# A change to a kernel

A Trainium2 kernel in raw Bass. Each change is traced through the code before it is run; then its result is given, and at the end why.

## The inputs

From the reference program:

~~~python
kernel_name = 'mk_adj_resnorm_d4_adj_r2_f97d93'
~~~

The reference program's inputs, by name, type and shape:

~~~text
x: float32 [64, 128, 64]
adj: float32 [64, 128, 128]
nodemask: bool [64, 128]
L0_gnn_W_pre: float32 [128, 64]
L0_gnn_b_pre: float32 [64]
L0_gnn_W_post: float32 [832, 64]
L0_gnn_b_post: float32 [64]
L1_gnn_weight: float32 [64, 64]
L1_gnn_bias: float32 [64]
L2_gnn_W1: float32 [64, 128]
L2_gnn_b1: float32 [128]
L2_gnn_W2: float32 [128, 64]
L2_gnn_b2: float32 [64]
~~~

## The kernel

This version passes the check below. Parts that the changes do not touch are left out, as marked.

~~~python
from contextlib import ExitStack
import numpy as np
import concourse.bass as bass
from concourse import mybir
ALU = mybir.AluOpType
ACT = mybir.ActivationFunctionType
AX = mybir.AxisListType
F32 = mybir.dt.float32
BF16 = mybir.dt.bfloat16
I32 = mybir.dt.int32
U8 = mybir.dt.uint8
B, N, D, H = 64, 128, 64, 128
G = 8
NG = B // G
PAIRS = G // 2
C = G * D
LN_EPS = 1e-5
PNA_EPS = 1e-5
AVG_D_LOG = 4.86
DILATE_ABOVE = 10.0
TAUS = (0.25, 0.5, 0.75)
QUANTILE_WEIGHTS = (0.25, 0.5, 0.25)
NEG_BIG = 1.0e9
EMPTY = 2.0 ** 30
# ... lines 25 to 27 left out
MEMBER = 128.0
CAP0 = (128, 128, 128, 128, 96, 72, 48, 32, 16, 16, 16, 16, 16)
CAP2 = (128, 128, 128, 128, 96, 72, 48, 32, 16, 16, 16)
K0, K2 = len(CAP0), len(CAP2)
OFF0 = [sum(CAP0[:k]) for k in range(K0)]
# ... lines 33 to 35 left out
KR0 = (K0 + 1) * G
STEPS2 = K2 + 2
RANKS = int(np.ceil(max(TAUS) * (K2 - 1))) + 1
INV, RATIO, AMP, ATT, RDEN, MASK, RDEN1 = range(7)
NF = 7
ROWW = 3 * NF + 1
# ... lines 42 to 64 left out
    for number, layer in enumerate(layers):
        for a, b, _, high in layer:
# ... lines 67 to 71 left out
        for a, b, _, high in layer:
# ... lines 73 to 85 left out
ORDER = """
# ... lines 87 to 95 left out
    g2:0@0 e2:0@0 g2:1@0 e2:1@0 g2:2@0 e2:2@0 g2:3@0 e2:3@0
    c2@-1 c2e@-1 c3@-1 z2@-1 n2q@-1 n2d@-1 n2r@-1 n2x@-1 xr@-1 c6@-1 z3@-1 n3q@-1 n3d@-1 n3r@-1 n3x@-1 sc@-1
    lc@2 lr@2 lx@1
# ... lines 99 to 108 stand in the diff
        def sb(name, shape, dt=F32):
            return ctx.enter_context(nc.sbuf_tensor(name, shape, dt))
        def sem(name):
            return ctx.enter_context(nc.semaphore(name))
        PG = [ctx.enter_context(nc.psum_tensor(f"ring{k}", [128, 512], F32)) for k in range(2)]
        PT = ctx.enter_context(nc.psum_tensor("relab", [128, 1024], F32))
        PQ = ctx.enter_context(nc.psum_tensor("pna", [128, 1024], F32))
        PZ = ctx.enter_context(nc.psum_tensor("rest", [128, 1024], F32))
# ... lines 117 to 119 left out
        full128 = sb("full128", [128, 128], BF16)
        onesb = sb("onesb", [128, 512], BF16)
        row0 = sb("row0", [128, 128], BF16)
        row0e = sb("row0e", [128, 128], BF16)
        nege = sb("nege", [128, D], BF16)
        tie = sb("tie", [128, 512], BF16)
        tie8 = sb("tie8", [128, G], BF16)
        place = sb("place", [128, N])
        thr = sb("thr", [128, K0 + 1, G])
        rows3 = sb("rows3", [128, 128], BF16)
        rowsel = sb("rowsel", [KR0, G, 128], BF16)
        pcol = sb("pcol", [KR0, W0], BF16)
        cap0 = sb("cap0", [KR0, 1])
        colsel = sb("colsel", [128, 2, 32], BF16)
        step_at = sb("step_at", [32, 1])
# ... lines 135 to 141 stand in the diff
        not_member = sb("not_member", [128, 1])
        base = sb("base", [128, B])
        weights = sb("weights", [128, wpack.shape[1]])
        bdx = sb("bdx", [128, 2, 3 * D])
        bdw = sb("bdw", [128, 2, D])
# ... lines 147 to 153 stand in the diff
        mask8 = sb("mask8", [128, B], U8)
        maskb = sb("maskb", [128, B], BF16)
        deg = sb("deg", [128, B])
        rows = sb("rows", [128, NF, B])
        rowlo = sb("rowlo", [128, NF, B])
        rowsb = sb("rowsb", [128, B, ROWW], BF16)
        rtmp = sb("rtmp", [128, 2, B])
        raw = weights[:, 0:9 * D].rearrange("p (k d) -> p k d", k=9)
        bdqp = weights[:, 9 * D:9 * D + 256]
        wat = weights[:, 9 * D + 256:9 * D + 384]
# ... lines 164 to 173 left out
        P = sb("P", [128, G, N])
# ... lines 175 to 179 left out
        nkS = sb("nkS", [KR0, NG])
# ... lines 181 to 192 left out
        ovs = sb("ovs", [32, PAIRS, N])
        hot = sb("hot", [128, G, W0], BF16)
        emp = sb("emp", [KR0, W0], BF16)
# ... lines 196 to 205 left out
        rp = sb("rp", [128, G, D])
        wv = sb("wv", [128, G, D])
        m4 = sb("m4", [128, G, 2, D])
        ys = sb("ys", [128, G // 2, 2, D])
        yy = sb("yy", [128, G // 2, D])
# ... lines 211 to 222 left out
        xr = sb("xr", [128, G, D])
        xo = sb("xo", [128, G, D])
        excess = sb("excess", [128, 4])
# ... lines 226 to 244 left out
        made = sem("made")
        logs_in, logs, rows_in, rows_ok = (sem(n) for n in ("logs_in", "logs", "rows_in", "rows_ok"))
        wdve, vps, wok = sem("wdve"), sem("vps"), sem("wok")
# ... lines 248 to 258 left out
        def before(eng, name, t, back=1, per=1, k=None):
            if t.fast and t.n >= back:
                eng.wait_ge(s[name], (t.n - back) * per + (per if k is None else k))
        def flat(ap):
            return ap.rearrange("p g d -> p (g d)")
        def bank(ps, k):
            return ps[:, k * 512:(k + 1) * 512]
        def parse(order):
            parsed = []
            for entry in order.split():
                name, lag = entry.split("@")
# ... lines 270 to 284 stand in the diff
                for j in range(2 if kind != "w" else 1):
                    at = 2 * k + j if kind != "w" else k
# ... lines 287 to 289 left out
        noted = dict(g0=count_fill("g0", 2 * G, "slot0"), g2=count_fill("g2", 2 * PAIRS, "slot2"),
                     wr=count_fill("w", RANKS, "weighed"))
# ... lines 292 to 304 left out
        CHUNK = 16
# ... lines 306 to 308 left out
        FIRST, OTHERS = slice(0, CHUNK), slice(CHUNK, B)
        def sync_fast(sp):
            part = sync_steps(sp)
# ... lines 312 to 324 left out
            sp.wait_ge(stored, 16 * B)
        def tensor_steps(pe):
# ... lines 327 to 333 left out
            def kc(t):
                pe.wait_ge(s["cm"], given(t))
                before(pe, "sgnT", t)
                new(PT[:, 0:G], identb[:, :], tie8[:, :])
                for g in range(G):
                    last = add(PT[:, g:g + 1], Cm[:, g, :], full128[:, 0:1])
# ... lines 340 to 345 stand in the diff
                last.then_inc(s["kb_ps"], 1)
            def yr(t):
                pe.wait_ge(s["P"], given(t))
# ... lines 349 to 352 left out
            def ap(t):
                pe.wait_ge(s["ysb"], given(t))
                for g in range(G):
                    last = new(cols(PT, g), P[:, g, :], Ysb[:, g, :])
                last.then_inc(s["ap_ps"], 1)
            def sm(t, b=0):
# ... lines 359 to 364 stand in the diff
                else:
                    pe.wait_ge(s["gt"], given(t))
# ... lines 367 to 379 left out
            def p1(t):
# ... lines 381 to 390 left out
            def va(t):
# ... lines 392 to 397 left out
                            add(PT[:, g * N + 32 * b:g * N + 32 * b + 32], Pb[:, g, :], dts[:, b, g, :])
                            last = add(PT[32 * b:32 * b + 32, g * N:(g + 1) * N], dts[:, b, g, :], Pb[:, g, :])
# ... lines 400 to 405 stand in the diff
                for a in range(2):
                    last = mm(PT[0:32, 0:512], colsel[:, a, :], validT[:, a:G:2, :], start=a == 0, stop=a == 1)
# ... lines 408 to 411 left out
            def xt(t):
                pe.wait_ge(s["P"], given(t))
                pe.wait_ge(xn_in, 16 * given(t))
                before(pe, "zf", t, 1, 2)
                for g in range(G):
                    a, c = g % 2, g // 2
                    last = new(PQ[64 * a:64 * a + 64, c * N:(c + 1) * N], xn[:, g, :], P[:, g, :])
# ... lines 419 to 424 stand in the diff
                        last = add(cols(PQ, c, 256), xT[:, c, :], bdqp)
                last.then_inc(s["qp_ps"], 1)
            def ss(t):
# ... lines 428 to 432 left out
            def mt(t):
# ... lines 434 to 438 left out
                last.then_inc(s["mT_ps"], 1)
            def g0(t, g):
# ... lines 441 to 446 stand in the diff
                        pe.wait_ge(s[last[0]], last[1])
                    new(PG[which][:, 0:hi - lo], rowsel[:, g, :], emp[:, lo:hi])
                    pe.wait_ge(s["hot0"], given(t, K0, slots_in))
# ... lines 450 to 453 left out
            def yl(t, h):
                pe.wait_ge(s["mTs"], given(t))
                pe.wait_ge(s["mx"], given(t))
                if h:
                    pe.wait_ge(s["zf"], given(t, 2, h))
# ... lines 459 to 466 left out
            def b1(t):
# ... lines 468 to 474 left out
            def b2(t):
# ... lines 476 to 480 left out
            def b3(t):
# ... lines 482 to 485 left out
            def g2(t, c):
                if c == 0:
                    pe.wait_ge(s["parts2"], given(t))
                for j, (lo, hi, slots_in) in enumerate(((0, SPLIT2, 3), (SPLIT2, W2, K2))):
# ... lines 490 to 494 left out
                    pe.wait_ge(s["hot2"], given(t, K2, slots_in))
                    for a in range(2):
                        add(ps[64 * a:64 * a + 64, 0:hi - lo], nege[:, :], hot[:, 2 * c + a, lo:hi])
                    for part in range(3):
                        for a in range(2):
                            done = add(ps[64 * a:64 * a + 64, 0:hi - lo], parts2[:, 2 * c + a, part, :],
                                       hot[:, 2 * c + a, lo:hi])
# ... lines 502 to 507 stand in the diff
                new(PG[which][:, 0:PAIRS * CAP2[r]], delta[:, r, :, :].rearrange("p a d -> p (a d)"),
                    sgnT[t.n % KEEP][:, :, 0:CAP2[r]]).then_inc(s["w_ps"], 1)
            def c2(t):
                ahead = min(t.n + 1, NG - 1) if t.fast else t.n
                pe.wait_ge(s["xT2"], ahead + 1)
                pe.wait_ge(s["z1"], ahead + 1)
# ... lines 514 to 517 left out
            def c3(t):
# ... lines 519 to 523 left out
            def c6(t):
# ... lines 525 to 528 left out
            def general0(t):
                pe.wait_ge(s["parts0"], given(t))
                with pe.Fori(0, N) as m:
                    pe.wait_ge(s["pick"], t.g * (2 * N) + m + 1)
                    for h in range(2):
                        new(PG[h][:, :], row0e[:, :], onesb[:, :])
                        for g in range(4 * h, 4 * h + 4):
                            at, src = cols(PG[h], g % 4), hot[:, g, 0:N]
# ... lines 537 to 561 left out
            return dict(kc=kc, kb=kb, yr=yr, ap=ap, sm=sm, p1=p1, dt=dt, va=va, p2=p2, cr=cr, xt=xt, qp=qp, ss=ss, mt=mt,
                        g0=g0, yl=yl, b1=b1, b2=b2, b3=b3, g2=g2, wr=wr, c2=c2, c3=c3, c6=c6,
# ... lines 564 to 574 stand in the diff
            A = nc.scalar.activation
            def rank(t):
# ... lines 577 to 583 left out
                last.then_inc(s["rank"], 1)
            def ysb(t):
                act.wait_ge(s["y_ps"], given(t))
                act.wait_ge(s["cm"], given(t))
                A(flat(Ysb[:, :, :]), PT[:, :], ACT.Copy).then_inc(s["ysb"], 1)
            def adj(t):
                act.wait_ge(s["ap_ps"], given(t))
                before(act, "z3_ps", t, KEEP)
                A(flat(adjP[t.n % KEEP][:, :, :]), PT[:, :], ACT.Copy).then_inc(s["adjP"], 1)
            def kn(t, b=0):
# ... lines 594 to 596 left out
                A(keyN[:, :, :], PT[:, 512:772].rearrange("p (k n) -> p k n", k=2)[:, :, 0:N], ACT.Relu,
                  bias=not_member[:, 0:1]).then_inc(s["keyN"], 1)
                A(dcol[:, :, :], PT[:, 640:770 + 130].rearrange("p (k n) -> p k n", k=2)[:, :, 0:2],
                  ACT.Copy).then_inc(s["dcol"], 1)
            def k1(t):
# ... lines 602 to 604 left out
            def dtc(t, b=0):
# ... lines 606 to 692 left out
            def n2q(t):
                before(act, "rd3", t)
                square(t, sqB, zB, ("z2", given(t)), "sq2")
            def n2r(t):
                root(t, stB, "rd2", "sd2")
            def n3q(t):
                square(t, sqB, zB, ("z3", given(t)), "sq3")
            def n3r(t):
                root(t, stB, "rd3", "sd3")
            def b1e(t):
                act.wait_ge(s["ax_ps"], given(t))
                before(act, "z1_ps", t)
                A(flat(AxT[:, :, :]), PZ[:, 0:512], ACT.Copy).then_inc(s["AxT"], 1)
            def b3e(t):
                act.wait_ge(s["xT2_ps"], given(t))
                before(act, "hT_ps", t, 2)
                A(flat(x2T[t.n % 2][:, :, :]), PZ[:, 0:512], ACT.Copy).then_inc(s["xT2"], 1)
            def xh(t):
                act.wait_ge(s["x2"], given(t))
                before(act, "g2_ps", t, 1, 2 * PAIRS)
                A(parts2[:, :, 0, :], x2[t.n % 2][:, :, :], ACT.Copy).then_inc(s["xh"], 1)
            def c2e(t):
# ... lines 715 to 718 left out
            return dict(rank=rank, ysb=ysb, adj=adj, kn=kn, k1=k1, dtc=dtc, vt=vt, k2=k2, sg=sg, xs=xs, qo=qo, ac=ac,
                        sd=sd, mts=mts, e0=e0, e2=e2, n0q=n0q, n0r=n0r, n1q=n1q, n1r=n1r, n2q=n2q, n2r=n2r, n3q=n3q,
                        n3r=n3r, b1e=b1e, b3e=b3e, xh=xh, c2e=c2e)
        def scalar_fast(act):
            part = scalar_steps(act)
# ... lines 724 to 732 stand in the diff
            def own(ins):
                count[0] += 1
# ... lines 735 to 770 stand in the diff
                V.memset(biasb[:, :, :], 0.0)
                V.memset(bdx[:, :, :], 0.0)
# ... lines 773 to 824 stand in the diff
                at = [rowsb[:, graphs, k * NF:(k + 1) * NF] for k in range(3)]
                src, low = (x[:, :, graphs].rearrange("p f b -> p b f") for x in (rows, rowlo))
                own(V.tensor_copy(at[0], src))
                own(V.tensor_tensor(low, src, at[0], ALU.subtract))
                own(V.tensor_copy(at[1], low))
                own(V.tensor_tensor(low, low, at[1], ALU.subtract))
                own(V.tensor_copy(at[2], low))
                pool.sem_inc(rows_ok, 1)
# ... lines 833 to 839 left out
            def pb(t):
                pool.wait_ge(s["P"], given(t))
                before(pool, "va_ps", t)
                V.tensor_copy(flat(Pb[:, :, :]), flat(P[:, :, :])).then_inc(s["Pb"], 1)
            def se(t):
                pool.wait_ge(s["p1_ps"], given(t))
                V.affine_select(out=selfT[:, :, :], in_=maskP[:, :, :], compare_op=ALU.not_equal, fill=1.0, base=0,
                                pattern=[[0, G], [-1, N]], channel_multiplier=1).then_inc(s["selfT"], 1)
            def sk(t, b=0):
# ... lines 849 to 873 left out
            def we(t):
# ... lines 875 to 878 left out
                V.tensor_tensor(wv[:, :, :], wv[:, :, :], QQ[:, :, 1, :], ALU.add).then_inc(s["we"], 1)
            def yy_(t, h):
                pool.wait_ge(s["ys"], given(t, 2, h + 1))
                if t.n or h:
                    pool.wait_ge(s["zf"], given(t, 2, h))
                V.tensor_tensor(yy[:, :, :], ys[:, :, 0, :], ys[:, :, 1, :], ALU.add).then_inc(s["yy"], 1)
            def p2p(t):
                pool.wait_ge(s["xh"], given(t))
                before(pool, "g2_ps", t, 1, 2 * PAIRS)
                parts(x2[t.n % 2][:, :, :], lambda k: parts2[:, :, k, :]).then_inc(s["parts2"], 1)
            def ov(t):
                pool.wait_ge(s["sgnT"], given(t))
                if t.n:
                    pool.wait_ge(s["ovs"], t.n)
                V.tensor_tensor(flat(ovs[:, :, :]), flat(ovs[:, :, :]), flat(sgnT[t.n % KEEP][:, :, :]),
                                ALU.add).then_inc(s["ovs"], 1)
            def xr_(t):
                pool.wait_ge(s["x3"], given(t))
                before(pool, "z3", t)
                V.tensor_tensor(xr[:, :, :], x3[:, :, :], factor(t, RDEN1), ALU.mult).then_inc(s["xr"], 1)
            def sc(t):
                pool.wait_ge(s["xo"], given(t))
                pool.wait_ge(s["rowP"], given(t))
                for g in range(G):
# ... lines 903 to 916 stand in the diff
            marks = {}
# ... lines 918 to 924 left out
            def own(ins):
                mark("own", ins)
                need("own")
# ... lines 928 to 931 left out
            def degrees(graphs):
                for k in range(graphs.start // CHUNK, graphs.stop // CHUNK):
                    dve.wait_ge(deg_in[k], 16)
                    own(V.tensor_reduce(deg[:, k * CHUNK:(k + 1) * CHUNK], chunk[k], AX.X, ALU.add))
                V.tensor_scalar(rtmp[:, 0, graphs], deg[:, graphs], 1.0, None, ALU.add).then_inc(logs_in, 1)
            def factors(graphs, number):
                dve.wait_ge(logs_in, number)
                own(V.reciprocal(rows[:, RDEN, graphs], rtmp[:, 0, graphs]))
                own(V.tensor_scalar(rows[:, RDEN, graphs], rows[:, RDEN, graphs], FLT_MAX, None, ALU.min))
                V.tensor_scalar(rows[:, RDEN1, graphs], rows[:, RDEN, graphs], 1.0, None, ALU.add)
                own(V.tensor_scalar(rows[:, RATIO, graphs], deg[:, graphs], 1.0, None, ALU.max))
                own(V.reciprocal(rows[:, INV, graphs], rows[:, RATIO, graphs]))
                own(V.tensor_tensor(rows[:, RATIO, graphs], deg[:, graphs], rows[:, INV, graphs], ALU.mult))
                dve.wait_ge(logs, number)
                own(V.tensor_scalar(rows[:, AMP, graphs], rtmp[:, 1, graphs], 1.0 / AVG_D_LOG, None, ALU.mult))
                own(V.tensor_scalar(rtmp[:, 0, graphs], rtmp[:, 1, graphs], PNA_EPS, None, ALU.max))
# ... lines 948 to 953 stand in the diff
                degrees(FIRST)
                factors(FIRST, 1)
# ... lines 956 to 962 stand in the diff
                own(V.tensor_scalar(rawmean[:, :], rawmean[:, :], 1.0 / D, None, ALU.mult))
                V.tensor_tensor(raw[:, :, :], raw[:, :, :], per_row(rawmean[:, :]), ALU.subtract).then_inc(wdve, 1)
                dve.wait_ge(wdve, 1)
# ... lines 966 to 973 left out
                for k in range(3):
                    own(V.tensor_copy(biasp[:, :, :], biasr[:, :, :]))
                    at = slice(32 * k, 32 * k + 1)
# ... lines 977 to 982 left out
                    for j in (2, 3):
                        V.tensor_copy(biasb[at, j, :].rearrange("p (g d) -> p g d", g=G),
# ... lines 985 to 998 stand in the diff
                at = tmp[0:32, 128:134].rearrange("p (h k) -> p h k", h=2)
                for k in range(3):
# ... lines 1001 to 1007 stand in the diff
                own(V.tensor_tensor(z[:, :, :, :], z[:, :, :, :], z1[:, :, :, :], ALU.max))
                own(V.tensor_scalar(z[:, :, :, :], z[:, :, :, :], -1.0, 1.0, ALU.mult, ALU.add))
# ... lines 1010 to 1021 left out
                dve.sem_inc(wok, 1)
            def cm_(t):
                dve.wait_ge(c_in, 16 * given(t))
                before(dve, "kb_ps", t)
                V.tensor_scalar(flat(Cm[:, :, :]), flat(Cc[:, :, :]), 0.0, None, ALU.is_gt).then_inc(s["cm"], 1)
            def kcn(t):
                dve.wait_ge(s["kc_ps"], given(t))
# ... lines 1029 to 1039 stand in the diff
                V.tensor_tensor(P[:, :, :], place[:, :].unsqueeze(1).broadcast_to([128, G, N]),
                                per_row(ssum[:, :], N), ALU.is_equal).then_inc(s["P"], 1)
            def nb(t, b=0):
                dve.wait_ge(s["ysb"], given(t))
                if t.dil(b) > 1:
                    dve.wait_ge(s["sm_ps"], t.dil(b) - 1)
                at = slice(32 * b, 32 * b + 32)
                V.scalar_tensor_tensor(out=nbY[:, :, :], in0=P[:, :, at], scalar=HUGE, in1=Ysb[:, :, at],
                                       op0=ALU.mult, op1=ALU.is_lt).then_inc(s["nbY"], 1)
            def mp(t):
                dve.wait_ge(s["adjP"], given(t))
                before(dve, "va_ps", t)
                V.tensor_scalar(flat(maskP[:, :, :]), flat(adjP[t.n % KEEP][:, :, :]), 0.0, None,
                                ALU.is_gt).then_inc(s["maskP"], 1)
            def rw(t):
# ... lines 1055 to 1064 left out
            def dr(t, b=0):
# ... lines 1066 to 1073 left out
                for blk in range(2):
                    last = V.scalar_tensor_tensor(out=drop[:, blk, :], in0=keyN[:, blk, :], scalar=skp[:, 5, blk:blk + 1],
                                                  in1=drop[:, blk, :], op0=ALU.is_equal, op1=ALU.add)
                last.then_inc(s["drop"], 1)
# ... lines 1078 to 1084 stand in the diff
                before(dve, "g2_ps", t, 1, 2 * PAIRS)
                for k in range(lo, hi):
                    V.tensor_scalar(hot[:, :, OFF0[k]:OFF0[k] + CAP0[k]], key1[:, :, 0:CAP0[k]], k + 1.0, None,
                                    ALU.is_equal).then_inc(s["hot0"], 1)
            def h2(t, lo, hi):
                dve.wait_ge(s["key2"], given(t))
                dve.wait_ge(s["g0_ps"], given(t, 2 * G))
                for k in range(lo, hi):
                    V.tensor_scalar(hot[:, :, OFF2[k]:OFF2[k] + CAP2[k]], key2[t.n % 2][:, :, 0:CAP2[k]], k + 1.0, None,
                                    ALU.is_equal).then_inc(s["hot2"], 1)
            def ng(t):
                dve.wait_ge(s["qh"], given(t))
                dve.wait_ge(s["parts0p"], given(t))
                V.tensor_scalar(parts0[:, :, :, 1, :].rearrange("p g k d -> p (g k) d"),
                                parts0[:, :, :, 0, :].rearrange("p g k d -> p (g k) d"), -1.0, None,
                                ALU.mult).then_inc(s["parts0"], 1)
            def me(t):
                dve.wait_ge(s["acs"], given(t))
                dve.wait_ge(s["rp"], given(t))
                before(dve, "mT_ps", t)
                V.tensor_tensor(m4[:, :, 0, :], rp[:, :, :], QQ[:, :, 0, :], ALU.add).then_inc(s["mean"], 1)
            def va2(t):
                dve.wait_ge(s["we"], given(t))
# ... lines 1108 to 1110 left out
            def tr(t):
                dve.wait_ge(s["slot0"], given(t, 2 * G))
                def at(k, n, c=None):
# ... lines 1114 to 1121 left out
                mark("wide", V.scalar_tensor_tensor(out=mxT, in0=at(0, 128), scalar=-NEG_BIG, in1=at(1, 128),
                                                    op0=ALU.max, op1=ALU.max))
# ... lines 1124 to 1158 left out
                V.tensor_tensor(flat(zF[:, :, :]), PZ[:, 512:1024], flat(x1[:, :, :]), ALU.add).then_inc(s["z1"], 1)
# ... lines 1160 to 1201 left out
            def z2_(t):
# ... lines 1203 to 1207 left out
                V.tensor_tensor(zB[:, :, :], zB[:, :, :], x2[t.n % 2][:, :, :], ALU.add).then_inc(s["z2"], 1)
            def n2d(t):
                summed(t, stB, sqB, "sq2", "rd2")
            def n2x(t):
# ... lines 1212 to 1214 left out
            def z3_(t):
# ... lines 1216 to 1218 left out
                dve.wait_ge(s["xr"], given(t))
                V.tensor_tensor(zB[:, :, :], zB[:, :, :], xr[:, :, :], ALU.add).then_inc(s["z3"], 1)
            def n3d(t):
                summed(t, stB, sqB, "sq3", "rd3")
            def n3x(t):
# ... lines 1224 to 1226 left out
            def restart():
                dve.wait_ge(s["chain_dve"], count[0])
                dve.sem_clear(s["chain_dve"])
                count[0] = 0
                marks.clear()
            def flip_fills():
                own(V.tensor_scalar(row0e[:, :], row0e[:, :], -1.0, None, ALU.mult))
                own(V.tensor_scalar(nege[:, :], nege[:, :], -1.0, None, ALU.mult))
# ... lines 1235 to 1249 stand in the diff
                own(V.tensor_scalar(earlier, earlier, 1.0, None, ALU.is_equal))
                dve.wait_ge(s["yl_ps"], given(t, 2))
# ... lines 1252 to 1254 left out
                for k in range(3):
                    own(V.tensor_scalar(post[:, k, :], cntN, -1.0, TAUS[k], ALU.add, ALU.mult))
                row = PG[0][:, :].rearrange("p (g d) -> p g d", g=G)
# ... lines 1258 to 1265 stand in the diff
                    own(V.tensor_tensor(one, mine, row, ALU.is_lt))
                    own(V.tensor_tensor(two, mine, row, ALU.is_le))
# ... lines 1268 to 1280 left out
                        else:
                            own(V.tensor_tensor(gsum[:, :, :], gsum[:, :, :], one, ALU.add))
# ... lines 1283 to 1289 stand in the diff
                V.tensor_tensor(x2T[t.n % 2][:, :, :], x2T[t.n % 2][:, :, :],
                                PT[:, 0:512].rearrange("p (c n) -> p c n", c=PAIRS), ALU.add).then_inc(s["o2T"], 1)
            def check_counts():
                own(V.tensor_reduce(excess[0:KR0, 2:3], nkS[:, :], AX.X, ALU.max))
                own(V.tensor_tensor(excess[0:KR0, 0:1], excess[0:KR0, 2:3], cap0[:, :], ALU.is_gt))
                dve.wait_ge(s["ovs"], NG)
# ... lines 1296 to 1301 left out
                own(V.tensor_reduce(excess[0:32, 1:2], tmp.rearrange("p c n -> p (c n)"), AX.X, ALU.max))
                V.tensor_tensor(excess[:, 3:4], excess[:, 0:1], excess[:, 1:2], ALU.max).then_inc(over_a, 1)
# ... lines 1304 to 1324 stand in the diff
            block.tensor(tensor_fast)
            block.scalar(scalar_fast)
# ... lines 1327 to 1342 left out
        with nc.If(any_over > 0):
            for n in range(NG, 2 * NG):
                t = Turn(n)
                with nc.Block() as block:
                    @block.sync
                    def _(sp):
                        part = sync_steps(sp)
# ... lines 1350 to 1360 left out
                        pool.sem_clear(s["chain_pool"])
# ... lines 1362 to 1364 left out
                        dve.sem_clear(s["chain_dve"])
# ... lines 1366 to 1373 left out
    x, adj = a["x"], a["adj"]
# ... lines 1375 to 1384 left out
        at = 9 * D
# ... lines 1386 to 1409 left out
~~~

## The check

Each version is built for the chip and then run in the instruction-level simulator with its race detector on. The run must end, and the outputs must be finite and agree with the reference within bounds. A version can fail by a data race, a semaphore race, a deadlock, NaN or inf, wrong values, a read of memory that it has not written, or a refusal by the build. The simulator fills memory that was never written with NaN and refuses most reads of bytes that still belong to an earlier tile.

## Change 1, to the kernel above

~~~diff
--- before.py
+++ after.py
@@ -99,10 +99,10 @@
 """
 def only(names):
     return " ".join(x for x in ORDER.split() if x.partition("@")[0].partition(":")[0] in names.split())
-TENSOR_ORDER = only("kc kb yr ap sm p1 dt va p2 cr xt qp ss mt g0 yl b1 b2 b3 g2 wr c2 c3 c6")
-SCALAR_ORDER = only("rank ysb adj kn k1 dtc vt k2 sg xs qo ac sd mts e0 e2 n0q n0r n1q n1r n2q n2r n3q n3r b1e b3e xh c2e")
-VECTOR_ORDER = only("cm kcn P nb mp rw dr em h0 ng me va2 tr ys zf n0d n0x z1 n1d n1x h2 so wg ag z2 n2d n2x z3 n3d n3x")
-GPSIMD_ORDER = only("pb se sk p0 rp we yy p2p ov xr sc")
+TENSOR_ORDER = "pre:0@1 " + only("kc kb yr ap sm p1 dt va p2 cr xt qp ss mt g0 yl b1 b2 b3 g2 wr c2 c3 c6")
+SCALAR_ORDER = "pre:0@1 pre:1@0 " + only("rank ysb adj kn k1 dtc vt k2 sg xs qo ac sd mts e0 e2 n0q n0r n1q n1r n2q n2r n3q n3r b1e b3e xh c2e")
+VECTOR_ORDER = "pre:0@1 pre:1@1 pre:2@1 pre:3@1 pre:4@0 pre:5@0 " + only("cm kcn P nb mp rw dr em h0 ng me va2 tr ys zf n0d n0x z1 n1d n1x h2 so wg ag z2 n2d n2x z3 n3d n3x")
+GPSIMD_ORDER = "pre:0@1 pre:1@1 pre:2@1 pre:3@0 " + only("pb se sk p0 rp we yy p2p ov xr sc")
 SYNC_ORDER = only("lc lr lx")
 def adj_kernel(nc, x_nat, adj_rows, adj_cols, node_mask, wpack, wrows, out):
     with ExitStack() as ctx:
@@ -135,7 +135,11 @@
         cap2 = sb("cap2", [32, 1])
         steps_of = sb("steps_of", [32, 4])
         parity = sb("parity", [32, 2])
-        rank_no = sb("rank_no", [32, RANKS])
+        rank_no = sb("rank_no", [KR0, N])
+        row_no = sb("row_no", [KR0, 1], I32)
+        row_bits = sb("row_bits", [KR0, 4], I32)
+        row_is = sb("row_is", [KR0, 4])
+        slot_is = sb("slot_is", [KR0, K0])
         sel8 = sb("sel8", [KR0, G])
         delta = sb("delta", [32, RANKS, 2, D], BF16)
         eps = sb("eps", [128, 2])
@@ -147,7 +151,6 @@
         wmm = sb("wmm", [128, 3 * D])
         biasr = sb("biasr", [128, 4, D])
         biasm = sb("biasm", [128, 4])
-        biaso = sb("biaso", [128, 4, D])
         biasp = sb("biasp", [128, 4, D], BF16)
         biasb = sb("biasb", [128, 4, 512], BF16)
         rawmean = sb("rawmean", [128, 9])
@@ -270,15 +273,13 @@
                 name, _, which = name.partition(":")
                 parsed.append((name, [int(k) for k in which.split("-") if k], int(lag)))
             return parsed
-        def pipeline(order, part, between={}):
+        def pipeline(order, part):
             todo = parse(order)
             low, high = min(x[2] for x in todo), max(x[2] for x in todo)
             for number in range(-high, NG - low):
                 for name, which, lag in todo:
                     if 0 <= number + lag < NG:
                         part[name](Turn(number + lag), *which)
-                if number + high in between:
-                    between[number + high]()
         ring, fills = {}, []
         def count_fill(kind, per, ended):
             def note(t, k):
@@ -340,6 +341,7 @@
                 last.then_inc(s["kc_ps"], 1)
             def kb(t):
                 pe.wait_ge(s["kcN"], given(t))
+                pe.wait_ge(made, 2)
                 for h in range(2):
                     new(bank(PT, h), row0[:, :], tie[:, :])
                     last = add(bank(PT, h), full128[:, :], flat(Cm[:, 4 * h:4 * h + 4, :]))
@@ -359,6 +361,7 @@
                 pe.wait_ge(s["Pb"], given(t))
                 pe.wait_ge(s["adjP"], given(t))
                 pe.wait_ge(rows_ok, 1 if t.g < 2 else 2)
+                pe.wait_ge(made, 3)
                 pe.wait_ge(s["nbY"], t.dil(b))
                 if b:
                     pe.wait_ge(s["dts"], t.dil(b - 1))
@@ -400,6 +403,7 @@
                 last.then_inc(s["va_ps"], 1)
             def p2(t):
                 pe.wait_ge(s["validT"], given(t))
+                pe.wait_ge(made, 4)
                 places(validT, "p2_ps")
             def cr(t):
                 pe.wait_ge(s["key2"], given(t))
@@ -419,6 +423,7 @@
                 last.then_inc(s["xT_ps"], 1)
             def qp(t):
                 pe.wait_ge(s["xTs"], given(t))
+                pe.wait_ge(wok, 1)
                 for h in range(2):
                     new(bank(PQ, h), rows3[:, :], biasb[:, 0, :])
                     for c in (2 * h, 2 * h + 1):
@@ -441,6 +446,7 @@
                 if g == 0:
                     pe.wait_ge(s["parts0"], given(t))
                     pe.wait_ge(s["emp"], given(t))
+                    pe.wait_ge(wok, 2)
                 for j, (lo, hi, slots_in) in enumerate(((0, SPLIT0, 4), (SPLIT0, W0, K0))):
                     which, last = ring["g0", t.n, 2 * g + j]
                     if last:
@@ -502,6 +508,7 @@
                     done.then_inc(s["g2_ps"], 1)
             def wr(t, r):
                 pe.wait_ge(s["sgnT"], given(t))
+                pe.wait_ge(wok, 3)
                 which, last = ring["w", t.n, r]
                 if last:
                     pe.wait_ge(s[last[0]], last[1])
@@ -564,11 +571,12 @@
                         general0=general0, general2=general2)
         def tensor_fast(pe):
             part = tensor_steps(pe)
+            def pre(t, k):
+                if t.n == 0:
+                    pe.wait_ge(wdve, 1)
+                    nc.tensor.matmul(PZ[:, 0:3 * D], wat, flat(raw[:, 6:9, :]), start=True, stop=True).then_inc(vps, 1)
             pe.wait_ge(made, 1)
-            pe.wait_ge(wdve, 1)
-            nc.tensor.matmul(PQ[:, 0:3 * D], wat, flat(raw[:, 6:9, :]), start=True, stop=True).then_inc(vps, 1)
-            pe.wait_ge(wok, 1)
-            pipeline(TENSOR_ORDER, part)
+            pipeline(TENSOR_ORDER, dict(part, pre=pre))
             pe.wait_ge(over_a, 1)
             nc.tensor.transpose(PZ[0:1, 0:128], excess[:, 3:4], ident[:, :]).then_inc(over_b, 1)
         def scalar_steps(act):
@@ -724,9 +732,11 @@
             def logarithm(graphs, number):
                 act.wait_ge(logs_in, number)
                 nc.scalar.activation(rtmp[:, 1, graphs], rtmp[:, 0, graphs], ACT.Ln).then_inc(logs, 1)
-            act.wait_ge(made, 1)
-            logarithm(FIRST, 1)
-            pipeline(SCALAR_ORDER, part, {0: lambda: logarithm(OTHERS, 2)})
+            def pre(t, k):
+                if t.n == 0:
+                    logarithm((FIRST, OTHERS)[k], k + 1)
+            act.wait_ge(made, 3)
+            pipeline(SCALAR_ORDER, dict(part, pre=pre))
         def gpsimd_steps(pool):
             V = nc.gpsimd
             count = [0]
@@ -735,36 +745,36 @@
                 ins.then_inc(s["chain_pool"], 1)
                 pool.wait_ge(s["chain_pool"], count[0])
             def constants():
+                own(V.memset(onesb[:, :], 1.0))
+                V.memset(full128[:, :], 128.0)
                 own(V.memset(ident[:, :], 0.0))
                 own(V.affine_select(out=ident[:, :], in_=ident[:, :], compare_op=ALU.not_equal, fill=1.0,
                                     base=0, pattern=[[-1, 128]], channel_multiplier=1))
                 V.tensor_copy(identb[:, :], ident[:, :])
-                own(V.memset(onesb[:, :], 1.0))
-                V.memset(full128[:, :], 128.0)
+                own(V.iota(tie8[:, :], [[0, G]], base=127, channel_multiplier=-1, allow_small_or_imprecise_dtypes=True))
+                pool.sem_inc(made, 1)
+                V.memset(row0[:, :], 0.0)
+                own(V.memset(tie[:, :], 0.0))
+                own(V.memset(row0[0:1, :], 1.0))
+                own(V.iota(tie[0:1, :], [[0, 4], [-1, 128]], base=127, channel_multiplier=0,
+                           allow_small_or_imprecise_dtypes=True))
+                V.iota(place[:, :], [[2, N]], base=-126, channel_multiplier=0, allow_small_or_imprecise_dtypes=True)
+                own(V.iota(thr[:, :, :], [[-128, K0 + 1], [0, G]], base=-128, channel_multiplier=0,
+                           allow_small_or_imprecise_dtypes=True))
+                own(V.tensor_scalar(thr[:, :, :], thr[:, :, :], 0.5, None, ALU.add))
+                pool.sem_inc(made, 1)
+                V.iota(base[:, :], [[N, B]], base=0, channel_multiplier=0, allow_small_or_imprecise_dtypes=True)
+                V.iota(rowsb[:, :, ROWW - 1], [[0, B]], base=0, channel_multiplier=1,
+                       allow_small_or_imprecise_dtypes=True)
                 V.memset(umx[:, 0:1], 1.0)
                 V.memset(umx[:, 129:130], 1.0)
+                V.memset(not_member[:, :], -MEMBER)
+                V.memset(eps[:, 0:1], PNA_EPS)
+                V.memset(eps[:, 1:2], LN_EPS)
                 own(V.affine_select(out=umx[:, 1:129], in_=onesb[:, 0:128], compare_op=ALU.is_ge, fill=0.0,
                                     base=0, pattern=[[1, 128]], channel_multiplier=-1))
                 own(V.affine_select(out=umx[:, 1:129], in_=umx[:, 1:129], compare_op=ALU.not_equal, fill=MEMBER + 1.0,
                                     base=0, pattern=[[-1, 128]], channel_multiplier=1))
-                V.memset(row0[:, :], 0.0)
-                own(V.memset(tie[:, :], 0.0))
-                own(V.memset(row0[0:1, :], 1.0))
-                V.iota(tie[0:1, :], [[0, 4], [-1, 128]], base=127, channel_multiplier=0,
-                       allow_small_or_imprecise_dtypes=True).then_inc(s["chain_pool"], 1)
-                count[0] += 1
-                pool.wait_ge(s["chain_pool"], count[0])
-                V.iota(tie8[:, :], [[0, G]], base=127, channel_multiplier=-1, allow_small_or_imprecise_dtypes=True)
-                V.iota(place[:, :], [[2, N]], base=-126, channel_multiplier=0, allow_small_or_imprecise_dtypes=True)
-                own(V.iota(thr[:, :, :], [[-128, K0 + 1], [0, G]], base=-128, channel_multiplier=0,
-                           allow_small_or_imprecise_dtypes=True))
-                V.tensor_scalar(thr[:, :, :], thr[:, :, :], 0.5, None, ALU.add)
-                V.memset(not_member[:, :], -MEMBER)
-                V.memset(eps[:, 0:1], PNA_EPS)
-                V.memset(eps[:, 1:2], LN_EPS)
-                V.iota(base[:, :], [[N, B]], base=0, channel_multiplier=0, allow_small_or_imprecise_dtypes=True)
-                V.iota(rowsb[:, :, ROWW - 1], [[0, B]], base=0, channel_multiplier=1,
-                       allow_small_or_imprecise_dtypes=True)
                 own(V.memset(rows3[:, :], 0.0))
                 for k in range(3):
                     own(V.memset(rows3[32 * k:32 * k + 1, :], 1.0))
@@ -773,52 +783,16 @@
                 own(V.memset(bdw[:, :, :], 0.0))
                 pool.sem_inc(made, 1)
             def tables():
+                V.iota(row_no[:, :], [[0, 1]], base=0, channel_multiplier=1)
+                V.iota(rank_no[:, :], [[1, N]], base=0, channel_multiplier=0, allow_small_or_imprecise_dtypes=True)
+                V.memset(ovs[:, :, :], 0.0)
+                V.memset(excess[:, :], 0.0)
+                V.memset(nege[:, :], -EMPTY)
                 own(V.memset(row0e[:, :], 0.0))
                 own(V.memset(row0e[0:1, :], EMPTY))
-                V.memset(nege[:, :], -EMPTY)
-                V.memset(ovs[:, :, :], 0.0)
-                V.memset(excess[:, :], 0.0)
                 own(V.memset(colsel[:, :, :], 0.0))
                 for a in range(2):
-                    V.memset(colsel[:, a, a:2 * STEPS2:2], 1.0)
-                V.memset(step_at[:, :], 0.5 - (STEPS2 - 1))
-                V.memset(cap2[:, :], -126.0)
-                V.memset(steps_of[:, 0:1], 0.0)
-                V.memset(steps_of[:, 1:2], 0.0)
-                V.memset(steps_of[:, 2:3], 0.5)
-                V.memset(steps_of[:, 3:4], -0.5)
-                V.memset(parity[:, :], 0.0)
-                V.memset(sel8[:, :], 0.0)
-                own(V.memset(cap0[:, :], 0.0))
-                def stair(tile, k, value, wide):
-                    return V.affine_select(out=tile, in_=tile, compare_op=ALU.is_ge, fill=float(value),
-                                           base=-wide * (k + 1), pattern=[[0, 1]], channel_multiplier=1)
-                for k in range(STEPS2 - 2, -1, -1):
-                    stair(step_at[:, :], k, 0.5 - k, 2)
-                    stair(cap2[:, :], k, 2 * (CAP2[k - 1] if k else N) - 126, 2)
-                    stair(steps_of[:, 0:1], k, k - 1 if k else K2 - 1, 2)
-                    stair(steps_of[:, 1:2], k, k - 2 if k else 0, 2)
-                    stair(steps_of[:, 3:4], k, -0.5 if k > 1 else 0.0, 2)
-                    V.affine_select(out=parity[:, :], in_=parity[:, :], compare_op=ALU.not_equal, fill=1.0,
-                                    base=-2 * k, pattern=[[-1, 2]], channel_multiplier=1)
-                    own(V.iota(rank_no[:, :], [[1, RANKS]], base=0, channel_multiplier=0,
-                               allow_small_or_imprecise_dtypes=True))
-                for k in range(K0 - 1, -1, -1):
-                    stair(cap0[:, :], k, CAP0[k], G)
-                    own(V.affine_select(out=sel8[:, :], in_=sel8[:, :], compare_op=ALU.not_equal, fill=1.0,
-                                        base=-G * k, pattern=[[-1, G]], channel_multiplier=1))
-                V.tensor_copy(rowsel[:, :, :], sel8[:, :].unsqueeze(2).broadcast_to([KR0, G, 128]))
-                def each_slot(do):
-                    for k in range(K0):
-                        last = do(k, pcol[:, OFF0[k]:OFF0[k] + CAP0[k]])
-                    own(last)
-                each_slot(lambda k, at: V.iota(at, [[1, CAP0[k]]], base=0, channel_multiplier=0,
-                                               allow_small_or_imprecise_dtypes=True))
-                each_slot(lambda k, at: V.affine_select(out=at, in_=at, compare_op=ALU.is_ge, fill=-1.0, base=-G * k,
-                                                        pattern=[[0, CAP0[k]]], channel_multiplier=1))
-                each_slot(lambda k, at: V.affine_select(out=at, in_=at, compare_op=ALU.is_ge, fill=-1.0,
-                                                        base=G * k + G - 1, pattern=[[0, CAP0[k]]],
-                                                        channel_multiplier=-1))
+                    own(V.memset(colsel[:, a, a:2 * STEPS2:2], 1.0))
                 pool.sem_inc(made, 1)
             def split_rows(graphs, number):
                 pool.wait_ge(rows_in, number)
@@ -903,14 +877,15 @@
                     nc.gpsimd.indirect_dma_start(
                         out=out, out_offset=bass.IndirectOffsetOnAxis(ap=idx[t.n % ROWKEEP][:, g:g + 1], axis=0),
                         in_=xo[:, g, :], in_offset=None).then_inc(stored, 16)
-            return dict(constants=constants, tables=tables, split_rows=split_rows, pb=pb, se=se, sk=sk, p0=p0, rp=rpd,
+            once = (constants, lambda: split_rows(FIRST, 1), tables, lambda: split_rows(OTHERS, 2))
+            def pre(t, k):
+                if t.n == 0:
+                    once[k]()
+            return dict(pre=pre, pb=pb, se=se, sk=sk, p0=p0, rp=rpd,
                         we=we, yy=yy_, p2p=p2p, ov=ov, xr=xr_, sc=sc)
         def gpsimd_fast(pool):
             part = gpsimd_steps(pool)
-            part["constants"]()
-            part["split_rows"](FIRST, 1)
-            part["tables"]()
-            pipeline(GPSIMD_ORDER, part, {0: lambda: part["split_rows"](OTHERS, 2)})
+            pipeline(GPSIMD_ORDER, part)
         def vector_steps(dve):
             V = nc.vector
             count = [0]
@@ -948,6 +923,7 @@
                 own(V.reciprocal(rtmp[:, 1, graphs], rtmp[:, 0, graphs]))
                 V.tensor_scalar(rows[:, ATT, graphs], rtmp[:, 1, graphs], AVG_D_LOG, None, ALU.mult).then_inc(rows_in, 1)
             def prepare():
+                dve.wait_ge(made, 3)
                 dve.wait_ge(mask_in, 16)
                 V.tensor_copy(maskb[:, :], mask8[:, :])
                 own(V.tensor_copy(rows[:, MASK, :], mask8[:, :]))
@@ -956,7 +932,7 @@
             def weigh_in():
                 dve.wait_ge(w_in, 16)
                 dve.wait_ge(bias_in, 16)
-                dve.wait_ge(made, 1)
+                dve.wait_ge(made, 3)
                 V.tensor_tensor(raw[0:64, 0, :], raw[0:64, 0, :], ident[0:64, 0:64], ALU.add)
                 own(V.tensor_tensor(raw[64:128, 0, :], raw[64:128, 0, :], ident[64:128, 64:128], ALU.add))
                 own(V.tensor_reduce(rawmean[:, :], raw[:, :, :], AX.X, ALU.add))
@@ -985,14 +961,51 @@
                                       biasp[at, j:j + 1, :].broadcast_to([1, G, D]))
                     own(V.tensor_tensor(biasr[:, :, :], biasr[:, :, :], biasp[:, :, :], ALU.subtract))
                 dve.wait_ge(vps, 1)
-                v = PQ[:, 0:3 * D].rearrange("p (f d) -> p f d", f=3)
+                v = PZ[:, 0:3 * D].rearrange("p (f d) -> p f d", f=3)
                 for a in range(2):
                     at = slice(64 * a, 64 * a + 64)
                     V.tensor_tensor(bdx[at, a, 0:D], v[at, 0, :], raw[at, 0, :], ALU.add)
                     own(V.tensor_copy(bdx[at, a, D:3 * D].rearrange("p (f d) -> p f d", f=2), v[at, 1:3, :]))
                 dve.sem_inc(wok, 1)
+            def tables():
+                dve.wait_ge(made, 4)
+                for k, (how, by) in enumerate(((ALU.logical_shift_right, 3), (ALU.bitwise_and, 7),
+                                               (ALU.logical_shift_right, 1), (ALU.bitwise_and, 1))):
+                    last = V.tensor_scalar(row_bits[:, k:k + 1], row_no[:, :], by, None, how)
+                own(last)
+                own(V.tensor_copy(row_is[:, :], row_bits[:, :]))
+                slot, graph = row_is[:, 0:1], row_is[:, 1:2]
+                step, odd = row_is[0:32, 2:3], row_is[0:32, 3:4]
+                V.tensor_scalar(slot_is[:, :], rank_no[:, 0:K0], slot, None, ALU.is_equal)
+                own(V.tensor_scalar(sel8[:, :], rank_no[:, 0:G], graph, None, ALU.is_equal))
+                V.tensor_copy(rowsel[:, :, :], sel8[:, :].unsqueeze(2).broadcast_to([KR0, G, 128]))
+                for k in range(K0):
+                    V.tensor_scalar(pcol[:, OFF0[k]:OFF0[k] + CAP0[k]], rank_no[:, 0:CAP0[k]], 1.0, slot_is[:, k:k + 1],
+                                    ALU.add, ALU.mult)
+                V.tensor_scalar(step_at[:, :], step, -1.0, 0.5, ALU.mult, ALU.add)
+                V.tensor_scalar(parity[:, 0:2], rank_no[0:32, 0:2], odd, None, ALU.is_equal)
+                V.tensor_scalar(steps_of[:, 1:2], step, -2.0, 0.0, ALU.add, ALU.max)
+                V.memset(steps_of[:, 2:3], 0.5)
+                V.tensor_scalar(steps_of[:, 3:4], step, 1.5, -0.5, ALU.is_gt, ALU.mult)
+                V.tensor_scalar(cap0[:, :], slot, 0.0, 128.0, ALU.mult, ALU.add)
+                V.tensor_scalar(cap2[:, :], step, 0.0, 2.0 * 128 - 126, ALU.mult, ALU.add)
+                V.tensor_scalar(steps_of[:, 0:1], step, 0.5, float(K2), ALU.is_lt, ALU.mult)
+                own(V.tensor_scalar(row_is[0:32, 1:2], step, K2 + 0.5, None, ALU.is_lt))
+                own(V.tensor_tensor(parity[:, :], parity[:, :], row_is[0:32, 1:2].broadcast_to([32, 2]), ALU.mult))
+                V.scalar_tensor_tensor(out=steps_of[:, 0:1], in0=step, scalar=-1.0, in1=steps_of[:, 0:1],
+                                       op0=ALU.add, op1=ALU.add)
+                for k in range(1, K0 + 1):
+                    less = CAP0[k - 1] - (CAP0[k] if k < K0 else 0)
+                    if less:
+                        own(V.tensor_scalar(row_is[:, 1:2], slot, k - 0.5, -float(less), ALU.is_gt, ALU.mult))
+                        own(V.tensor_tensor(cap0[:, :], cap0[:, :], row_is[:, 1:2], ALU.add))
+                for k in range(1, K2 + 1):
+                    less = CAP2[k - 1] - (CAP2[k] if k < K2 else 0)
+                    if less:
+                        own(V.tensor_scalar(row_is[0:32, 1:2], step, k + 0.5, -2.0 * less, ALU.is_gt, ALU.mult))
+                        own(V.tensor_tensor(cap2[:, :], cap2[:, :], row_is[0:32, 1:2], ALU.add))
+                dve.sem_inc(wok, 1)
             def rank_weights():
-                dve.wait_ge(made, 2)
                 tmp = flat(zB[:, :, :])
                 z = tmp[0:32, 0:6 * RANKS].rearrange("p (h k r) -> p h k r", h=2, k=3)
                 z1 = tmp[0:32, 256:256 + 6 * RANKS].rearrange("p (h k r) -> p h k r", h=2, k=3)
@@ -1001,7 +1014,7 @@
                     V.tensor_scalar(at[:, :, k], steps_of[:, 0:2], TAUS[k], None, ALU.mult)
                 own(V.memset(tmp[0:32, 140:141], 0.0))
                 for h in range(2):
-                    last = V.tensor_tensor(z[:, h, :, :], rank_no[:, :].unsqueeze(1).broadcast_to([32, 3, RANKS]),
+                    last = V.tensor_tensor(z[:, h, :, :], rank_no[0:32, 0:RANKS].unsqueeze(1).broadcast_to([32, 3, RANKS]),
                                            at[:, h, :].unsqueeze(2).broadcast_to([32, 3, RANKS]), ALU.subtract)
                 own(last)
                 own(V.tensor_scalar(z1[:, :, :, :], z[:, :, :, :], -1.0, None, ALU.mult))
@@ -1029,11 +1042,13 @@
                 before(dve, "rank", t)
                 before(dve, "sm_ps", t)
                 V.tensor_scalar(kcN[:, :], PT[:, 0:G], -1.0, 0.5, ALU.mult, ALU.add).then_inc(s["kcN"], 1)
+                dve.wait_ge(made, 2)
                 dve.wait_ge(s["kcN"], given(t))
                 V.tensor_tensor(gt[:, :, :], kcN[:, :].unsqueeze(1).broadcast_to([128, K0 + 1, G]), thr[:, :, :],
                                 ALU.is_le).then_inc(s["gt"], 1)
             def P_(t):
                 dve.wait_ge(s["rank"], given(t))
+                dve.wait_ge(made, 2)
                 before(dve, "ap_ps", t)
                 before(dve, "xT_ps", t)
                 before(dve, "Pb", t)
@@ -1078,7 +1093,7 @@
             def em(t):
                 dve.wait_ge(s["rowP"], given(t))
                 before(dve, "g0_ps", t, 1, 2 * G)
-                V.tensor_scalar(emp[:, :], pcol[:, :], nkS[:, t.g:t.g + 1], -EMPTY, ALU.is_ge,
+                V.tensor_scalar(emp[:, :], pcol[:, :], nkS[:, t.g:t.g + 1], -EMPTY, ALU.is_gt,
                                 ALU.mult).then_inc(s["emp"], 1)
             def h0(t, lo, hi):
                 dve.wait_ge(s["key1"], given(t))
@@ -1235,15 +1250,15 @@
             def general0(t):
                 dve.wait_ge(s["key1"], given(t))
                 own(V.memset(mxT, -NEG_BIG))
+                restart()
                 with dve.Fori(0, N) as m:
-                    restart()
                     V.tensor_scalar(hot[:, :, 0:N], key1[:, :, :], 0.0, ident[:, bass.ds(m, 1)], ALU.is_gt,
                                     ALU.mult).then_inc(s["pick"], 1)
                     dve.wait_ge(s["gen_ps"], t.g * N + m + 1)
                     for h in range(2):
                         own(V.tensor_tensor(mxT[:, 4 * h:4 * h + 4, :], mxT[:, 4 * h:4 * h + 4, :],
                                             PG[h][:, :].rearrange("p (g n) -> p g n", g=4), ALU.max))
-                restart()
+                    restart()
                 dve.sem_inc(s["mx"], 1)
             def general2(t):
                 own(V.tensor_tensor(earlier, umx[:, 1:129], identb[:, :], ALU.subtract))
@@ -1258,8 +1273,8 @@
                 ranks = PG[1][:, :].rearrange("p (g d) -> p g d", g=G)
                 mine = x2[t.n % 2][:, :, :]
                 one, two = gtmp[:, 0, :, :], gtmp[:, 1, :, :]
+                restart()
                 with dve.Fori(0, N) as m:
-                    restart()
                     V.tensor_copy(pick, identb[:, bass.ds(m, 1)].broadcast_to([128, N])).then_inc(s["pick"], 1)
                     dve.wait_ge(s["row_ps"], t.g * N + m + 1)
                     own(V.tensor_copy(vcol, PT[:, 0:G]))
@@ -1283,7 +1298,7 @@
                     own(V.tensor_tensor(gsum[:, :, :], gsum[:, :, :], per_row(vcol), ALU.mult))
                     own(V.tensor_tensor(gsum[:, :, :], gsum[:, :, :], row, ALU.mult))
                     own(V.tensor_tensor(gmax[:, :, :], gmax[:, :, :], gsum[:, :, :], ALU.add))
-                restart()
+                    restart()
                 dve.sem_inc(s["gagg"], 1)
                 dve.wait_ge(s["agT_ps"], t.g + 1)
                 dve.wait_ge(s["xT2"], given(t))
@@ -1304,21 +1319,17 @@
                 dve.wait_ge(over_b, 1)
                 own(V.tensor_reduce(over[0:1, :], PZ[0:1, 0:128], AX.X, ALU.max))
                 V.tensor_copy(overi[0:1, :], over[0:1, :]).then_inc(over_c, 1)
-            return dict(prepare=prepare, weigh_in=weigh_in, rank_weights=rank_weights, degrees=degrees, factors=factors,
-                        flip_fills=flip_fills, cm=cm_, kcn=kcn, P=P_, nb=nb, mp=mp, rw=rw, dr=dr, em=em, h0=h0, h2=h2,
+            once = (prepare, weigh_in, tables, rank_weights, lambda: degrees(OTHERS), lambda: factors(OTHERS, 2))
+            def pre(t, k):
+                if t.n == 0:
+                    once[k]()
+            return dict(pre=pre, flip_fills=flip_fills, cm=cm_, kcn=kcn, P=P_, nb=nb, mp=mp, rw=rw, dr=dr, em=em, h0=h0, h2=h2,
                         ng=ng, me=me, va2=va2, tr=tr, ys=ys_, zf=zf_, n0d=n0d, n0x=n0x, z1=z1_, n1d=n1d, n1x=n1x, so=so,
                         wg=wg, ag=ag, z2=z2_, n2d=n2d, n2x=n2x, z3=z3_, n3d=n3d, n3x=n3x, general0=general0,
                         general2=general2, check_counts=check_counts)
         def vector_fast(dve):
             part = vector_steps(dve)
-            dve.wait_ge(made, 1)
-            part["prepare"]()
-            part["weigh_in"]()
-            def others():
-                part["rank_weights"]()
-                part["degrees"](OTHERS)
-                part["factors"](OTHERS, 2)
-            pipeline(VECTOR_ORDER, part, {0: others})
+            pipeline(VECTOR_ORDER, part)
             part["check_counts"]()
         with nc.Block() as block:
             block.sync(sync_fast)
~~~

### Trace

1. Hunks in order.
 - Order strings: `pre:k@1` and `pre:k@0` entries go in front of the tensor, scalar, vector and gpsimd orders.
 - SBUF: `rank_no` becomes [112,128]; `row_no`, `row_bits`, `row_is` and `slot_is` are new; `biaso` goes.
 - `pipeline`: `between` goes.
 - `kb`, `sm`, `p2`: waits `made` 2, 3, 4. `qp`, `g0`, `wr`: waits `wok` 1, 2, 3.
 - PE: the weight product becomes `pre` and targets PZ[:,0:192] instead of PQ.
 - ACT: the logarithms become `pre`, after `made` 3.
 - Pool: constants are reordered, with `made` raised three times; `tables` shrinks and raises it to 4.
 - DVE: new `tables`; waits `made` 3, 4 and 2; `rank_weights` moves earlier; `em` uses `is_gt`.
 - `general0`, `general2`: `restart()` goes before the loop and to the body's end.

2. Pipeline placement. With top lag 1, the loop starts at number = -1, so `pre:k@1` gets Turn(0) in the first round, ahead of the other entries. `pre:k@0` gets Turn(0) at the head of number 0, which is where `between[0]` ran, after the first round. For Turn(1) to Turn(7), `if t.n == 0` makes them empty. The lags of most entries are in left-out lines; the printed ones for these engines are 0 or -1. A lag above 1 would run ahead of `pre`, but nothing printed shows one.

3. Deadlock at the start? Pool `constants` contains no foreign wait and raises `made` to 3. ACT passes `made` 3 and waits `logs_in` 1. DVE `prepare` passes `made` 3, reduces the first degrees, raises `logs_in`, waits `logs` 1 and raises `rows_in` to 1. Pool's `split_rows(FIRST,1)` then passes, raises `rows_ok`, runs `tables` and raises `made` to 4. DVE `weigh_in` raises `wdve` before `dve.wait_ge(vps, 1)`; PE `pre` needs only `made` 1 and `wdve` 1. DVE `tables` then waits `made` 4, which needs only `rows_in` 1. No circle.
 At round 0, DVE `pre:4` raises `logs_in` to 2, `pre:5` needs `logs` 2 from ACT `pre:1@0`, and Pool `pre:3@0` needs `rows_in` 2. Each stands where its old callback stood. Closed.

4. `wok` numbering. `weigh_in` ends in `dve.sem_inc(wok, 1)`, the new `tables` in another, and `rank_weights` keeps its final one. The order is 1, 2, 3, all from the DVE. `qp` needs `biasb` and `bdx` (1), `g0` needs `rowsel` (2), `wr` needs `delta` (3). The levels match.

5. `made` numbering. Level 1 follows an owned `tie8`, with `identb` and `full128` earlier on the queue; these are the operands of `kc`. Level 2 covers `row0`, `tie`, `place`, `thr`, matching `kb`, `kcn` and `P_`. Level 3 covers `umx`, `not_member`, `eps`, `rows3`, `bdx`, `bdw`. Level 4 covers `colsel`, `row0e`, `nege`, `ovs`, `excess`, `rank_no`, `row_no`. Does an increment pass an unowned Pool write on another Q7 core? The Trainium skill warns that consecutive Pool instructions are no barrier between cores. Completion needs all eight, and each core starts the next instruction only after its own share of the last; an owned later instruction is therefore finished only after the earlier ones. Each group ends in an owned one. Within `constants`, `umx` reads `onesb`, owned at the top, and row 0 of `tie` is rewritten after the owned zero fill. Closed.

6. PZ instead of PQ. The 192 fp32 columns are 768 bytes, within one bank. Could a later PE write into PZ meet DVE's read of `v`? `kc(0)` waits `s["cm"]`, and DVE issues `cm(0)` after `weigh_in`, whose last read is owned. Every later PE write in the printed order is behind that wait. Closed.

7. Same-engine hazards in DVE `tables`. The four `row_bits` writes end in an owned one, then `row_is` is owned. `slot_is` precedes the owned `sel8`, so `rowsel` and `pcol` read finished data. `steps_of[:, 0:1]` is written before the owned `row_is[0:32,1:2]`, then read by the `scalar_tensor_tensor`. `row_is[:,1:2]` is rewritten only after its readers, `sel8`, `parity` and the `cap` adds, which are all owned. In the `cap0` loop each pair is owned twice. The last owned instruction precedes `sem_inc`, covering `rowsel` and `pcol`. Closed.

8. Operands. `row_no` and `row_bits` are both int32, with integer shifts and masks, where raw-bit mode is exact. The pointer scalars `slot`, `graph`, `odd` and `slot_is[:, k:k + 1]` are fp32 [P,1]. All operands start at partition 0, so no quadrant mismatch arises. `rank_no` gains 472 bytes per partition, and `biaso` frees 1024; space is not threatened.

9. Values of `sel8` and `pcol`. The old `sel8` was zero in rows 104 to 111; the new one is one there. Does that add a spurious -EMPTY? For slot 13, `slot_is` is 0 in columns 0 to 12, so `pcol` is 0, and `emp` = (0 > nkS) gives 0 for a count. Inside its slot, `pcol` is j+1, and j+1 > n equals the old j >= n; 128 is exact in bf16. Outside, 0 > n is false as -1 >= n was. The `nkS` writer is left out, but `check_counts` treats it as a count. `sel8` has no other printed reader. Harmless.

10. `cap0`: start 128; at slot 4, 32 is taken, giving 96; slot 5, 72; slot 8, 16; slot 13 loses 16 to give 0. The old stair gave 0 there too. `cap2`: step 0 and step 1 give 130; step 5 is 130-64 = 66 = 2*96-126; step 12 gives -126. All agree.

11. Steps. K2 = 11, STEPS2 = 13. `steps_of[:,0]`: step 0 gives 11-1 = 10, step 5 gives 4, both as before. `steps_of[:,1]` at step 1 is 0 where the old was -1; is that felt? `steps_of[:,3]` is 0 there in both, so the factor should remove it. Its use is in left-out lines. `parity` is one for steps 0 to 11 and zero after, as before, so the different finite positions at steps 12 to 15 should vanish.
 `step_at` is 0.5-step; for steps 13 to 15 it is -12.5 to -14.5 instead of -11.5. `colsel` columns 26 to 31 stay zero, so the PT sums there are 0, and a sign gives -1 either way. The function in `sg` is left out; the name `sgnT` fits a sign.

12. `rank_weights` uses `zB` as scratch and now runs before any turn writes it. `steps_of` and `parity` come from the same engine, followed by owned instructions. The slice `rank_no[0:32, 0:RANKS]`, with RANKS = 9, holds 0 to 8 as before. `step_at`, read by another engine, is behind `cm(0)` or later DVE increments. Closed.

13. General loops. Old: the traced `restart` at the loop head waited for the pre-loop count on every trip. New: it clears before the loop; in `general0` each trip makes two owned increments, waits 2 at the end and clears. The first, middle and 128th trips all begin at 0, with the traced count at 0. After the loop the count is 0. Correct, and `general2` has the same form.

14. Weighing. No ordering break or value change is found on printed lines. The riskiest new access is PE's read of `rowsel` and DVE-built tables in place of Pool-built ones; `pe.wait_ge(wok, 2)` after owned DVE work closes it. The residue is left-out uses of `step_at`, `sel8` and the lags. The forecast is a pass.

Verdict before the run: it passes the check (chance of passing: 82 in 100).

### Result

The version passed the check.

## Why change 1 passed

A near version failed with a data race:

~~~text
RaceCondition: Single-core race (core 0)
WRITE(row_is) without proper synchronization with prior op READ(row_is) which is DVE instruction #83, but this WRITE is only synchronized with DVE instructions through #82.
Prior Instruction I-5787 : DVE TensorTensor wait:S[chain_dve]>=29 out=[dt.float32@parity_set:[[2, 32], [1, 2]]] in=[dt.float32@parity_set:[[2, 32], [1, 2]], dt.float32@row_is_set+1:[[4, 32], [0, 2]]] op=AluOpType.mult 
[cut]
~~~

From that version to this one:

~~~diff
--- before.py
+++ after.py
@@ -992,5 +992,5 @@
                 V.tensor_scalar(steps_of[:, 0:1], step, 0.5, float(K2), ALU.is_lt, ALU.mult)
                 own(V.tensor_scalar(row_is[0:32, 1:2], step, K2 + 0.5, None, ALU.is_lt))
-                V.tensor_tensor(parity[:, :], parity[:, :], row_is[0:32, 1:2].broadcast_to([32, 2]), ALU.mult)
+                own(V.tensor_tensor(parity[:, :], parity[:, :], row_is[0:32, 1:2].broadcast_to([32, 2]), ALU.mult))
                 V.scalar_tensor_tensor(out=steps_of[:, 0:1], in0=step, scalar=-1.0, in1=steps_of[:, 0:1],
                                        op0=ALU.add, op1=ALU.add)
~~~

The place most easily broken is the scratch column `row_is[:, 1:2]` in the new DVE `tables`. It is rewritten several times, and each rewrite needs its last reader finished.

`own(V.tensor_tensor(parity[:, :], parity[:, :], row_is[0:32, 1:2].broadcast_to([32, 2]), ALU.mult))` reads it. The `cap0` loop first writes it at k = 4, where `less` is 128 - 96 = 32. In between stands only an unowned `scalar_tensor_tensor`, which reads `row_is[0:32, 2:3]`, another column. `own` makes the queue wait for the parity product, so the write is ordered.

Without `own`, the near version stopped with `WRITE(row_is)` against that read. The message names the reader: TensorTensor, mult, out `parity_set`, in `row_is_set+1`. The cut hides the writer, likely the k = 4 `tensor_scalar`; it is synchronised only through #82, likely the owned `is_lt` write.

The deciding rule comes from the message: on VectorE, queue order alone does not order a rewrite behind another instruction's read. The Trainium skill measures unsafe read-after-write on VectorE, not this write-after-read; what a chip would do is not run.

The trace in hindsight. Step 7 decided it: it lists `parity` among the readers of `row_is[:,1:2]` that are owned before the rewrite, which is exactly what the near version lacked.

Step 8 is false in "`rank_no` gains 472 bytes per partition". The old tile held RANKS = 9 fp32, 36 bytes; the new one holds 128, 512 bytes: a gain of 476. `biaso` frees 1024, so the finding stands.

Step 4 is false in "`qp` needs `biasb` and `bdx` (1)". The printed `qp` reads `rows3`, `biasb`, `xT` and `bdqp`, a slice of `weights`, and not `bdx`. Its wait for `wok` 1 still covers `biasb`, so the finding stands.

The lags in step 2, the `nkS` writer in step 9 and the uses of `steps_of`, `parity` and `step_at` in step 11 rested on left-out lines. The pass settles them for the simulated inputs. The general loops of step 13 are settled only if the simulated inputs overflow the caps; otherwise they are not run.

To carry over. When table building moves to VectorE with a reused scratch column, check that each reader of the column is waited on before the next write to it, even on the same queue.
